# A change to a kernel

A Trainium2 kernel in raw Bass. Each change is traced through the code before it is run; then its result is given, and at the end why.

## The inputs

The reference program's inputs, by name, type and shape:

~~~text
L0_attn_x: float32 [8, 256, 128]
L0_attn_Wq: float32 [128, 128]
L0_attn_bq: float32 [128]
L0_attn_Wk: float32 [128, 128]
L0_attn_bk: float32 [128]
L0_attn_Wv: float32 [128, 128]
L0_attn_bv: float32 [128]
L0_attn_Wo: float32 [128, 128]
L0_attn_bo: float32 [128]
L0_ffn_wg: float32 [64, 128]
L0_ffn_shared_w1: float32 [768, 128]
L0_ffn_shared_w2: float32 [128, 384]
L0_ffn_expert_w1: float32 [64, 768, 128]
L0_ffn_expert_w2: float32 [64, 128, 384]
L1_attn_Wq: float32 [4, 128, 128]
L1_attn_bq: float32 [4, 128]
L1_attn_Wk: float32 [4, 128, 128]
L1_attn_bk: float32 [4, 128]
L1_attn_Wv: float32 [4, 128, 128]
L1_attn_bv: float32 [4, 128]
L1_attn_Wo: float32 [4, 128, 128]
L1_attn_bo: float32 [4, 128]
L1_attn_W1: float32 [4, 128, 512]
L1_attn_b1: float32 [4, 512]
L1_attn_W2: float32 [4, 512, 128]
L1_attn_b2: float32 [4, 128]
L1_attn_ln1_s: float32 [4, 128]
L1_attn_ln1_b: float32 [4, 128]
L1_attn_ln2_s: float32 [4, 128]
L1_attn_ln2_b: float32 [4, 128]
L1_attn_lnf_s: float32 [128]
L1_attn_lnf_b: float32 [128]
L1_ffn_w_router: float32 [128]
L1_ffn_w_block: float32 [128, 128]
~~~

## The kernel

This version passes the check below. Parts that the changes do not touch are left out, as marked.

~~~python
from contextlib import ExitStack
import numpy as np
import concourse.bass as bass
from concourse import mybir
ALU = mybir.AluOpType
ACT = mybir.ActivationFunctionType
AX = mybir.AxisListType
F32 = mybir.dt.float32
F16 = mybir.dt.float16
I32 = mybir.dt.int32
U32 = mybir.dt.uint32
P = 128
D = 128
# ... lines 14 to 16 left out
GT = 4
GROUP = GT * P
GROUPS = TOK // GROUP
HEADS, DH = 16, 8
NE, TOPK, CAP, FFN = 64, 8, 160, 384
FB = FFN // P
EG = 4
NEG = NE // EG
RA, RB = 32, 5
RING = 8
LAYERS, FF = 4, 512
FFB = FF // P
KEEP = int(SEQ * 0.75)
ARENA = 22528
EPS_LN, EPS_ATTN = 1e-5, 1e-6
ROUTED = D + NE
SKIP = 65536
C_HEAD = 0
C_SEL = C_HEAD + HEADS
C_ID = C_SEL + 32 * DH
C_CUM, C_ONES, C_TRI, C_A = (C_ID + P * k for k in range(1, 5))
C_B = C_A + RA * EG
# ... lines 39 to 45 stand in the diff
def constants():
# ... lines 47 to 54 stand in the diff
        s[:, 16 * (e % 2):16 * (e % 2) + 16] = c[:, C_HEAD:C_HEAD + HEADS]
    c[:, C_TRI:C_TRI + P] = r[:, None] < r[None, :]
    c[:, C_CUM:C_CUM + P] = r[:, None] <= r[None, :]
    c[:, C_A:C_A + RA * EG] = np.arange(RA * EG)[None, :] // EG
    c[:, C_B:C_B + RB * EG] = np.arange(RB * EG)[None, :] // EG - BIAS // RA
    c[:, C_ONES:C_ONES + P] = 1.0
    half = D // 2
    freq = np.exp(np.arange(half, dtype=np.float32) * np.float32(-np.log(10000.0) / (half - 1))).astype(np.float32)
    pos = (np.arange(SEQ, dtype=np.float32) + 1.0)[:, None] * freq[None, :]
    pe = np.concatenate([np.sin(pos), np.cos(pos)], axis=-1).astype(np.float32)
    c[:, C_PE:C_PE + 2 * D] = pe.reshape(2, P, D).transpose(1, 0, 2).reshape(P, 2 * D)
    c[:, C_EXP:C_EXP + EG] = (r[:, None] % EG) == np.arange(EG)[None, :]
    c[:, C_TOK:C_TOK + TILES] = r[:, None] + P * np.arange(TILES)[None, :] + 1.0
    for h in range(2):
        c[:, C_BEFORE + SEQ * h:C_BEFORE + SEQ * h + SEQ] = np.where(np.arange(SEQ)[None, :] < P * h + r[:, None],
                                                                     -np.finfo(np.float32).tiny, 0.0)
    return c
class Chain:
    def __init__(self, eng, sem):
        self.eng, self.sem, self.n, self.off = eng, sem, 0, 0
    def did(self, ins):
        ins.then_inc(self.sem, 1)
        self.n += 1
        return self.off + self.n
# ... lines 79 to 81 left out
        self.n0, self.per = self.n, per
# ... lines 83 to 87 left out
def program(nc, cst, xt0, xr0, l0w, l0p, l0r, bo0, l0s, ew, l1w, l1p, l1r, fin_r, mod_w, out):
    with ExitStack() as ctx:
# ... lines 90 to 92 left out
        def sem(name):
            if name not in sems:
                sems[name] = ctx.enter_context(nc.semaphore(name))
            return sems[name]
        bank = [ctx.enter_context(nc.psum_tensor(f"bank{i}", [P, 512], F32)) for i in range(8)]
        dispatch_dram = nc.dram_tensor("dispatch_rows", [TOK, ROUTED], F32).ap()
        returned_dram = nc.dram_tensor("returned_rows", [TOK * TOPK, D], F32).ap()
        C = sb("consts", [C_ALL])
        ident = C[:, C_ID:C_ID + P]
# ... lines 102 to 109 left out
        def carve(parts, at=0):
            made = {}
            for name, shape, dt in parts:
                n = int(np.prod(shape))
                words = n if dt != F16 else n // 2
                a = arena[:, at:at + words]
# ... lines 116 to 122 left out
                at += words
            assert at <= ARENA, at
            return made
        PRODS = 8
        A = carve([("xt", (TOK,), F32), ("w", (4 * P,), F32), ("z", (2, GT, 2 * D), F32), ("kp", (2, GT, D), F32),
                   ("ek", (GT, D), F32), ("q", (2, GROUP), F32), ("eq", (GROUP,), F32), ("rq", (GROUP,), F32),
                   ("kvp", (2, GT, DH * D), F32), ("prod", (4, GROUP), F32), ("kvm", (2, D), F32),
# ... lines 130 to 152 left out
        minus_one = sb("minus_one", [1])
# ... lines 154 to 159 left out
        carry = sb("carry", [2, NE], F16)
        index_parts = sb("index_parts", [2, 4, RB])
        route = small[:, 512:768]
        best8 = sb("best8", [TILES, 8])
        slots = sb("slots", [NEG, 2, RB])
        picked = sb("picked", [4, 2 * RB, EG])
        gather_all, scatter_all = sb("gather_all", [NEG, RB], U32), sb("scatter_all", [NEG, RB], U32)
        slot_gate = sb("slot_gate", [NEG, RB])
        picked_gate = sb("picked_gate", [RB, EG])
        TE = TILES * NE
# ... lines 170 to 181 stand in the diff
        late = [(a if len(a.shape) == 2 else a.rearrange("p i d -> p (i d)")) for a in late]
        layer_cols = sb("layer_cols", [LAYERS, LP])
        bq_up = sb("bq_up", [LAYERS])
        den1, rden1 = sb("den1", [2, GT, HEADS]), sb("rden1", [2, GT, HEADS])
        GOT, BACK = 8, 3
        got_at = [arena[:, at_mask:at_mask + RB * ROUTED], logits[:].rearrange("p i e -> p (i e)")[:, 0:RB * ROUTED],
                  gates[:].rearrange("p i e -> p (i e)")[:, 0:RB * ROUTED], small[:, 0:RB * ROUTED]]
        got_at += [arena[:, TILES * RA * EG // 2 * q:TILES * RA * EG // 2 * q + RB * ROUTED] for q in range(GOT - 4)]
        got = [a.rearrange("p (b c) -> p b c", c=ROUTED) for a in got_at]
        E = {"back": x1t[:, 0:BACK * RB * D].rearrange("p (u b c) -> p u b c", u=BACK, b=RB)}
        flat_hidden = hidden[:].rearrange("p a n -> p (a n)")
        at = 0
        for name, shape in (("xt", (2, EG, RB * RA)), ("yt", (2, RB, P)), ("silu", (2, FB * CAP)), ("prod", (2, FB * CAP))):
            n = int(np.prod(shape))
            E[name] = flat_hidden[:, at:at + n].rearrange("p (u n) -> p u n", u=2)
            if len(shape) == 3:
                E[name] = E[name].rearrange("p u (a b) -> p u a b", a=shape[1])
            at += n
        assert at <= 3 * FB * GROUP
# ... lines 201 to 203 left out
        def tiles(buf, g):
            return buf[:, GT * g:GT * (g + 1)]
        def cols(buf, g):
            return buf[:, bass.ds(g * GROUP, GROUP)]
        def bank3(b, n=P):
            return bank[b][:, 0:GT * n].rearrange("p (i n) -> p i n", n=n)
        def norm_stats(v, ch, kind, n, g, src, shifted=False):
            s = 2 * NORMS[kind][0] + g % 2
            for i in range(GT):
                k = ch.did(v.bn_stats(stats[:, s, i, :], src[:, i, :]))
            ch.after(k)
            v.sem_inc(sem("steps"))
            for i in range(GT):
                k = ch.did(v.bn_aggr(mv[:, s, i, :], stats[:, s, i, :]))
            ch.after(k)
            if shifted or kind in ("first", "second", "last"):
                v.tensor_scalar(neg_mean[:, s, :], mv[:, s, :, 0], -1.0, None, ALU.mult)
            v.tensor_scalar(veps[:, s, :], mv[:, s, :, 1], EPS_LN, None, ALU.add).then_inc(
# ... lines 222 to 228 left out
        def norm_shift(pool, kind, n, g):
# ... lines 230 to 232 left out
            pool.tensor_tensor(shift[:, s, :], neg_mean[:, s, :], rstd[:, s, :], ALU.mult).then_inc(
                sem(SHIFTS[kind][0]), 1)
        def norm_apply_scalar(act, kind, n, g, src, dst, done):
            s = 2 * NORMS[kind][0] + g % 2
            act.wait_ge(sem(SHIFTS[kind][0]), SHIFTS[kind][1] + n + 1)
            for i in range(GT):
                ins = act.activation(dst[:, i, :], src[:, i, :], ACT.Identity, bias=shift[:, s, i:i + 1],
                                     scale=rstd[:, s, i:i + 1])
            ins.then_inc(sem(done), 1)
        def norm_apply(v, kind, n, g, src, dst, done):
# ... lines 243 to 245 left out
            for i in range(GT):
                ins = v.tensor_scalar(dst[:, i, :], src[:, i, :], mv[:, s, i, 0:1], rstd[:, s, i:i + 1],
                                      ALU.subtract, ALU.mult)
# ... lines 249 to 251 left out
        def tiles_at(buf, g):
            return buf[:, bass.ds(g * GT, GT), :]
# ... lines 254 to 256 left out
        at = LW
        lrows = flat_ring[:, at:at + 4 * LAYERS * D].rearrange("p (l n) -> p l n", l=LAYERS)
        at += 4 * LAYERS * D
        mod_sb, fin_rows = flat_ring[:, at:at + 2 * D], flat_ring[:, at + 2 * D:at + 4 * D]
        at += 4 * D
        scores = flat_ring[:, at:at + 2 * GROUP].rearrange("p (s n) -> p s n", s=2)
        at += 2 * GROUP
        at_spare = at
        spare = [hidden[:].rearrange("p a n -> p (a n)")[:, TOPK * D * k:TOPK * D * (k + 1)] for k in range(4)]
        spare += [flat_ring[:, at + TOPK * D * k:at + TOPK * D * (k + 1)] for k in range(4)]
# ... lines 267 to 290 left out
                for j in range(GROUPS):
                    slot(l * GROUPS + (j - 1), GROUPS - 1 + j, l)
            if body:
                body(None)
            slot(ITEMS - 1, ITEMS - 1, 1)
            tail()
        def item(k, back):
            return 0 <= k - back < ITEMS
        def layer_of(l, k, back):
            return l + ((k - back) // GROUPS - 1)
# ... lines 301 to 307 stand in the diff
        xt, w0 = A["xt"], A["w"]
        W_Q, W_K, W_O = 0, P, 3 * P
        head = C[:, C_HEAD:C_HEAD + HEADS]
        E_ORDER = (0, 2, 4, 6, 1, 3, 5, 7)
        CUMS = 1 + DH
        BY_V = 2
        TAKEN = 3.0e38
        minus_top, top_sum, inv_sum = route[:, 0:16], route[:, 16:32], route[:, 32:48]
        best_exp = route[:, 64:192].rearrange("p (i k) -> p i k", k=TOPK)
        taken = route[:, 192:256]
        def hidden_banks(m):
# ... lines 319 to 324 left out
        def group_of(buf, g):
            return buf[:, GT * NE * g:GT * NE * g + GT * NE]
        def key_value_parts(g, odd, t):
            out = A["kvp"][:, g % 2, t, :].rearrange("p (e o h d) -> p o e h d", o=2, h=HEADS, d=DH)[:, odd]
            kp = A["kp"][:, g % 2, t, :].rearrange("p (h d) -> p h d", d=DH)
            val = A["z"][:, g % 2, t, D:2 * D].rearrange("p (e o h) -> p o e h", o=2, h=HEADS)[:, odd]
            return (out, kp.unsqueeze(1).to_broadcast([P, DH // 2, HEADS, DH]),
                    val.unsqueeze(3).to_broadcast([P, DH // 2, HEADS, DH]))
# ... lines 333 to 340 left out
        def _(sp):
# ... lines 342 to 345 left out
            sp.dma_start(C[:, 0:C_BLK], cst[:, 0:C_BLK]).then_inc(sem("first_consts_in"), 16)
# ... lines 347 to 351 left out
            sp.dma_start(C[:, C_BLK:], cst[:, C_BLK:]).then_inc(sem("consts_in"), 16)
# ... lines 353 to 358 left out
            rows = dispatch_dram.rearrange("(i p) c -> p i c", p=P)
            for g in range(GROUPS):
                sp.wait_ge(sem("x1_ready"), g + 1)
                sp.dma_start(rows[:, GT * g:GT * g + GT, 0:D], tiles(x1, g)).then_inc(sem("rows_out"), 16)
                if g:
                    sp.wait_ge(sem("gates_ready"), g)
                    sp.dma_start(rows[:, GT * (g - 1):GT * g, D:ROUTED], tiles(gates, g - 1)).then_inc(sem("rows_out"), 16)
            sp.wait_ge(sem("gates_ready"), GROUPS)
            sp.dma_start(rows[:, GT * (GROUPS - 1):, D:ROUTED], tiles(gates, GROUPS - 1)).then_inc(sem("rows_out"), 16)
# ... lines 368 to 373 left out
            sp.dma_start(lrows, l1r.rearrange("l a d -> l (a d)").partition_broadcast(P)).then_inc(sem("rows_in"), 16)
# ... lines 375 to 384 left out
            with sp.Fori(1, LAYERS) as l:
                w = l1w[bass.ds(l, 1)].rearrange("a p n -> (a p) n")
# ... lines 387 to 399 left out
        def _(pe):
            cum, ones = C[:, C_CUM:C_CUM + P], C[:, C_ONES:C_ONES + P]
            tile_of = lambda t: slice(P * t, P * t + P)
# ... lines 403 to 426 left out
            def sum_keys(g):
# ... lines 428 to 430 left out
                to = bank[3 + CUMS * g % 3]
                for t in range(GT):
                    if t % 2:
                        pe.matmul(to[:, tile_of(t)], A["kp"][:, g % 2, t - 1, :], ones, start=True, stop=False)
                    mm = pe.matmul(to[:, tile_of(t)], A["kp"][:, g % 2, t, :], cum, start=(t % 2 == 0), stop=True)
# ... lines 436 to 448 left out
            def first_state(g):
# ... lines 450 to 453 left out
                for b in range(2):
                    mm = pe.matmul(bank[1][:, P * b:P * b + P], A["kp"][:, g % 2, 2 * b, :],
                                   A["z"][:, g % 2, 2 * b, D:2 * D], start=True, stop=True)
                mm.then_inc(sem("state0_mm"), 1)
            def denominators(g):
# ... lines 459 to 463 left out
                for t in range(GT):
                    mm = pe.matmul(bank[0][:, HEADS * t:HEADS * t + HEADS],
                                   product_of(CUMS * g)[:, tile_of(t)], head, start=True, stop=True)
                mm.then_inc(sem("sums_mm"), 1)
            def sum_heads(g, half):
# ... lines 469 to 472 left out
                for i in range(4 * half, 4 * half + 4):
                    e = E_ORDER[i]
                    j = e // 2
                    mm = pe.matmul(bank[6][32 * j:32 * j + 32, :], C[:, C_SEL + 32 * e:C_SEL + 32 * e + 32],
                                   product_of(CUMS * g + 1 + i), start=(half == 0), stop=(half == 1))
                mm.then_inc(sem("sums_mm"), 1)
            def add_state(g):
                pe.wait_ge(sem("kvm0_ready"), g + 1)
                for b in range(2):
                    pe.matmul(bank[6][:, tile_of(2 * b + 1)], A["kvm"][:, b, :], A["q"][:, g % 2, tile_of(2 * b + 1)],
# ... lines 483 to 489 left out
            def attention_out(g, to):
# ... lines 491 to 493 left out
                if to == 7 and g >= 2:
                    pe.wait_ge(sem("rank_read"), g - 1)
                if to == 1:
                    pe.wait_ge(sem("inv_den_ready"), g + 1)
                for t in range(GT):
                    mm = pe.matmul(bank[to][:, tile_of(t)], A["ant"][:, tile_of(t)], w0[:, W_O:W_O + P],
# ... lines 500 to 524 left out
            def ranks(g):
# ... lines 526 to 533 left out
                wide = lambda row, n: row.unsqueeze(1).to_broadcast([P, n, NE])
# ... lines 535 to 612 left out
            def find_slots(call):
# ... lines 614 to 617 left out
                for k, q in enumerate(FOUND[call]):
                    pe.wait_ge(sem("one_hots_ready"), 2 * q + 2)
                    for u in range(2):
                        at = 2 * RB * EG * (2 * k + u)
                        lo = EG * (2 * q + u)
                        for i in range(TILES):
                            mm = pe.matmul(slot_bank(call)[:, at:at + 2 * RB * EG], a16[:, 2 * q + u, i, :],
# ... lines 625 to 659 left out
            def expert_hidden(n):
                for part in (1, 0):
                    for f in range(FB):
                        mm = pe.matmul(bank[2 * (n % 2) + part][:, CAP * f:CAP * f + CAP],
                                       ring[:, n % RING, P * (FB * part + f):P * (FB * part + f) + P],
# ... lines 665 to 751 left out
                for h in range(2):
                    for t in range(2):
                        mm = pe.matmul(bank[3 + h][:, 2 * D * t:2 * D * t + 2 * D],
                                       B["ht"][:, g, P * (2 * h + t):P * (2 * h + t) + P], w_qkv[:, P:3 * P],
                                       start=True, stop=True)
                    mm.then_inc(sem("kv1_mm"), 1)
            def sum_kv(n, k, g):
                pe.wait_ge(sem("kp_ready"), n + 1)
                if k == 0:
                    pe.wait_ge(sem("base_ready"), GROUPS)
# ... lines 762 to 777 stand in the diff
                if k >= 1:
                    pe.wait_ge(sem("at_ready"), n)
                turn(B["h"][:, g], 1, "turned2")
            def output(n, k, g, l):
                pe.wait_ge(sem("wo_then_o_in"), 16 * (l + 2))
                pe.wait_ge(sem("at_ready"), n + 1)
                if k < 2:
                    pe.wait_ge(sem("q1_ready"), n + 1)
                elif k < ITEMS - 1:
                    pe.wait_ge(sem("q1_ready"), n + 2)
                else:
# ... lines 789 to 850 left out
            def sum_processed(g):
                if g >= 2:
                    pe.wait_ge(sem(f"var{NORMS['last'][0]}_ready"), NORMS["last"][1] + g - 1)
                for part, done in ((tiles(state, g).rearrange("p i d -> p (i d)"), "x3_ready"), (B["q"][:, g], "gelu_ready")):
                    pe.wait_ge(sem(done), g + 1)
                    mm = pe.matmul(bank[3 + g % 2][:], ident, part, start=(done == "x3_ready"), stop=(done == "gelu_ready"))
# ... lines 857 to 943 left out
        def _(act):
            def parts_of_q(g):
# ... lines 946 to 948 left out
                act.activation(A["eq"], bank[0][:], ACT.Exp, bias=l0ps[:, 0:1])
                act.activation(A["rq"], bank[0][:], ACT.Relu, bias=l0ps[:, 0:1]).then_inc(sem("q_parts"), 1)
            def exp_of_k(g):
# ... lines 952 to 954 left out
                act.activation(A["ek"], A["z"][:, g % 2, :, 0:D], ACT.Exp, bias=minus_one[:]).then_inc(sem("ek0_ready"), 1)
            def widen_denominators(g):
# ... lines 957 to 959 left out
                act.activation(A["wide"].rearrange("p i (e h) -> p i e h", h=HEADS),
                               rden[:, g % 2].rearrange("p (i h) -> p i h", h=HEADS).unsqueeze(2).to_broadcast(
                                   [P, GT, DH, HEADS]), ACT.Copy).then_inc(sem("wide_ready"), 1)
# ... lines 963 to 973 left out
            def exp_gates(g):
                act.wait_ge(sem("best_ready"), g + 1)
                act.wait_ge(sem("logits_ready"), g + 1)
                act.activation(tiles(best_exp, g), tiles(best_exp, g), ACT.Exp).then_inc(sem("best_exp_ready"), 1)
                for i in range(GT * g, GT * g + GT):
                    ins = act.activation(gates[:, i, :], logits[:, i, :], ACT.Exp, bias=minus_top[:, i:i + 1])
# ... lines 980 to 1000 left out
            for made, at, n in ((tri16, C_TRI, P), (ones16, C_ONES, P), (a_code, C_A, RA * EG)):
                ins = act.activation(made[:], C[:, at:at + n], ACT.Copy)
            ins.then_inc(sem("codes_ready"), 1)
            for g in range(GROUPS):
# ... lines 1005 to 1019 left out
                if g == 1:
                    act.activation(b_code[:].rearrange("p (b q e) -> p b q e", b=RB, e=EG),
                                   C[:, C_B:C_B + RB * EG].rearrange("p (b e) -> p b e", e=EG).unsqueeze(2).to_broadcast(
                                       [P, RB, NEG, EG]), ACT.Copy)
                    act.activation(token16.rearrange("p (i e) -> p i e", e=NE),
                                   C[:, C_TOK:C_TOK + TILES].unsqueeze(2).to_broadcast([P, TILES, NE]),
# ... lines 1026 to 1031 left out
            act.activation(route[:, 63:64], minus_one[:], ACT.Exp)
# ... lines 1033 to 1064 left out
            def norm1_columns(n, g, l):
                act.wait_ge(sem("turned1"), n + 1)
                act.sem_inc(sem("steps"))
                act.activation(B["ht"][:, g], bank[0][:], ACT.Identity, bias=layer_col(l, 2),
                               scale=layer_col(l, 1)).then_inc(sem("ht_ready"), 1)
            def exp_q(n, k, g, l):
                act.wait_ge(sem("q1_mm"), n + 1)
                if k >= 2:
                    act.wait_ge(sem("q1_ready"), n - 1)
                act.sem_inc(sem("steps"))
                act.activation(B["eq"][:, g % 2], bank[2][:], ACT.Exp, bias=layer_col(l, 0)).then_inc(
                    sem("eq_ready"), 1)
            def exp_k(n, k, g):
# ... lines 1078 to 1084 stand in the diff
                act.activation(B["ht"][:, g], bank[1][:], ACT.Copy).then_inc(sem("at_ready"), 1)
            def apply_norm2(n, g):
                norm_apply_scalar(act, "norm2", n, g, tiles(state, g), B["h"][:, g], "h2_ready")
            def center_first():
                norm_apply_scalar(act, "final", 0, 0, tiles(state, 0), B["h"][:, 0], "centered")
            def norm2_columns(n, g, l):
                act.wait_ge(sem("turned3"), n + 1)
                act.sem_inc(sem("steps"))
                act.activation(B["ht"][:, g], bank[0][:], ACT.Identity, bias=layer_col(l, 4),
                               scale=layer_col(l, 3)).then_inc(sem("h2t_ready"), 1)
            def relus(n, g, l, which=range(FFB)):
                for f in which:
                    act.wait_ge(sem("up_mm"), FFB * n + f + 1)
                    act.sem_inc(sem("steps"))
                    act.activation(B["relu"][:, g % 2, f], bank[(3, 4, 6, 7)[f]][:], ACT.Relu,
                                   bias=layer_col(l, 5 + f)).then_inc(sem("relu_ready"), 1)
# ... lines 1101 to 1117 left out
            def twice(g):
                act.activation(B["kp"][:, g], tiles(state, g), ACT.Copy, scale=2.0).then_inc(sem("twice_ready"), 1)
# ... lines 1120 to 1132 left out
            def tail():
# ... lines 1134 to 1166 left out
                for f in range(GROUPS):
                    norm_apply_scalar(act, "last", f, f, B["kp"][:, f], B["h"][:, f], "out_ready")
# ... lines 1169 to 1172 left out
            def fill():
                act.activation(B["ek"][:, 0, 0, 0:1], minus_one[:], ACT.Exp)
# ... lines 1175 to 1197 left out
        def _(pool):
            pool.memset(zeros[:], 0.0).then_inc(sem("zeros_ready"), 1)
            pool.memset(minus_one[:], -1.0).then_inc(sem("minus_one_ready"), 1)
# ... lines 1201 to 1206 left out
            pool.indirect_dma_start(bo_bc[:], None, bo0[:, :],
                                    bass.IndirectOffsetOnAxis(ap=zeros[:, 0:1].bitcast(U32), axis=0)).then_inc(
                sem("bo_in"), 16)
            def key_values(g, odd, which):
                for t in which:
                    pool.tensor_tensor(*key_value_parts(g, odd, t), ALU.mult).then_inc(sem("kvp_ready"), 1)
            def add_bias(g):
# ... lines 1214 to 1216 left out
                pool.tensor_tensor(tiles(xr, g), tiles(xr, g), bo_bc[:].unsqueeze(1).to_broadcast([P, GT, D]),
                                   ALU.add).then_inc(sem("xr_ready"), 1)
# ... lines 1219 to 1234 left out
            def gather_block(Q, b):
# ... lines 1236 to 1240 left out
                pool.indirect_dma_start(got[Q % GOT][:, b, :], None, dispatch_dram[:, :],
                                        bass.IndirectOffsetOnAxis(ap=gather_all[:, Q, b:b + 1], axis=0)).then_inc(
                    sem(f"gathered{Q % GOT}"), 16)
            def scatter_block(Q, b):
                if b in (FIRST[0], REST[0]):
                    pool.wait_ge(sem("back_read"), 2 * Q + (1 if b in FIRST else 2))
                pool.indirect_dma_start(returned_dram[:, :],
                                        bass.IndirectOffsetOnAxis(ap=scatter_all[:, Q, b:b + 1], axis=0),
# ... lines 1249 to 1271 left out
            def row_of(l, k):
                return lrows[:, bass.ds(l, 1), D * k:D * k + D].to_broadcast([P, GT, D])
            def add_bo(n, g, l):
                pool.wait_ge(sem("h1_ready"), n + 1)
                pool.sem_inc(sem("steps"))
                pool.tensor_tensor(tiles(plus, g), tiles(state, g), row_of(l, 2), ALU.add).then_inc(sem("plus_bo"), 1)
            def add_b2(n, g, l):
                pool.wait_ge(sem("mid_ready"), n + 1)
                pool.sem_inc(sem("steps"))
                pool.tensor_tensor(tiles(plus, g), tiles(state, g), row_of(l, 3), ALU.add).then_inc(sem("plus_b2"), 1)
# ... lines 1282 to 1312 left out
            def add_last_bias(g):
                pool.wait_ge(sem("xr_then_fin_in"), 32)
                pool.wait_ge(sem("x_ready"), g + 1)
                pool.tensor_tensor(tiles(x2, g), tiles(x2, g), fin_rows[:, D:2 * D].unsqueeze(1).to_broadcast([P, GT, D]),
                                   ALU.add).then_inc(sem("plus_lnf"), 1)
# ... lines 1318 to 1344 left out
        def _(v):
            ch = Chain(v, sem("vector_step"))
            v.wait_ge(sem("l0p_then_mod_in"), 32)
            ch.after(ch.did(v.tensor_scalar(kv_bias[:, 0:D], kv_bias[:, 0:D], 1.0, None, ALU.add)))
            def add_kv_bias(g):
# ... lines 1350 to 1352 left out
                for h in range(2):
                    v.wait_ge(sem("kv_mm"), 2 * g + h + 1)
                    v.tensor_tensor(A["z"][:, g % 2, 2 * h:2 * h + 2, :],
                                    bank[1 + h][:].rearrange("p (i n) -> p i n", i=2),
                                    kv_bias[:].unsqueeze(1).to_broadcast([P, 2, 2 * D]), ALU.add).then_inc(
                        sem("z0_ready"), 1)
            def query(g):
# ... lines 1360 to 1362 left out
                v.scalar_tensor_tensor(A["q"][:, g % 2], A["eq"], 1.0, A["rq"], ALU.min, ALU.add).then_inc(
                    sem("q0_ready"), 1)
            def key(g):
# ... lines 1366 to 1369 left out
                v.scalar_tensor_tensor(A["kp"][:, g % 2], A["ek"], 1.0, A["z"][:, g % 2, :, 0:D], ALU.min,
                                       ALU.max).then_inc(sem("kp0_ready"), 1)
            def times_query(g, k):
# ... lines 1373 to 1377 left out
                v.tensor_tensor(product_of(c), bank[3 + c % 3][:], A["q"][:, g % 2], ALU.mult).then_inc(
                    sem("cum_read"), 1)
            def mask_state(g):
                v.wait_ge(sem("state0_mm"), g + 1)
                v.tensor_tensor(A["kvm"].rearrange("p b (e h) -> p b e h", h=HEADS),
                                bank[1][:, 0:2 * D].rearrange("p (b e h) -> p b e h", b=2, h=HEADS),
                                head.unsqueeze(1).unsqueeze(1).to_broadcast([P, 2, DH, HEADS]), ALU.mult).then_inc(
                    sem("kvm0_ready"), 1)
            def invert_denominators(g):
# ... lines 1387 to 1389 left out
                ch.after(ch.did(v.tensor_scalar(den[:, g % 2], bank[0][:, 0:GT * HEADS], EPS_ATTN, None, ALU.max)))
                v.reciprocal(rden[:, g % 2], den[:, g % 2]).then_inc(sem("rden_ready"), 1)
            def divide_first(g):
# ... lines 1393 to 1396 left out
                v.tensor_tensor(A["ant"], bank[6][:], A["inv"], ALU.mult).then_inc(sem("an_ready"), 1)
            def first_residual(g):
# ... lines 1399 to 1402 left out
                v.tensor_tensor(A["xs"], bank3(7 if g < GROUPS - 1 else 1), tiles(xr, g), ALU.add).then_inc(sem("xs_ready"), 1)
                v.wait_ge(sem("xs_ready"), g + 1)
                norm_stats(v, ch, "first", g, g, A["xs"])
            def best_of(g):
                v.wait_ge(sem("logits_ready"), g + 1)
                for i in range(GT * g, GT * g + GT):
                    k = ch.did(v.max(best8[:, i, :], logits[:, i, :]))
                ch.after(k)
                v.tensor_scalar(minus_top[:, GT * g:GT * g + GT], tiles(best8, g)[:, :, 0], -1.0, None, ALU.mult)
                v.tensor_tensor(tiles(best_exp, g), tiles(best8, g), tiles(best8, g)[:, :, 0:1].to_broadcast([P, GT, TOPK]),
                                ALU.subtract).then_inc(sem("best_ready"), 1)
            def masks_of(g):
                for t in range(GT):
                    k = ch.did(v.match_replace(replaced[:, t, :], best8[:, GT * g + t, :], logits[:, GT * g + t, :], TAKEN))
# ... lines 1417 to 1419 left out
            def places_of(g):
# ... lines 1421 to 1424 left out
                v.tensor_tensor_scan(group_of(place16, g), new_token[:], mask, 0.0, ALU.mult, ALU.add)
                if g < GROUPS - 1:
                    if g >= 2:
                        v.wait_ge(sem("rank_mm"), g)
                    ch.after(ch.did(v.tensor_reduce(taken, mask.rearrange("p (i e) -> p e i", i=GT), AX.X, ALU.add)))
                    if g:
                        ins = v.tensor_tensor(carry[:, (g + 1) % 2, :], taken, carry[:, g % 2, :], ALU.add)
# ... lines 1432 to 1434 left out
            def invert_sums(g):
                v.wait_ge(sem("best_exp_ready"), g + 1)
                ch.after(ch.did(v.tensor_reduce(top_sum[:, GT * g:GT * g + GT], tiles(best_exp, g), AX.X, ALU.add)))
                ch.after(ch.did(v.tensor_scalar(top_sum[:, GT * g:GT * g + GT], top_sum[:, GT * g:GT * g + GT],
                                                float(np.finfo(np.float32).eps), None, ALU.max)))
                v.reciprocal(inv_sum[:, GT * g:GT * g + GT], top_sum[:, GT * g:GT * g + GT]).then_inc(
                    sem("inv_sum_ready"), 1)
            def split_ranks(g):
# ... lines 1443 to 1446 left out
                v.scalar_tensor_tensor(group_of(logits_i, g), bank[7][:, 0:GT * NE], -float(BIAS), group_of(R["mask"], g),
                                       ALU.add, ALU.mult).then_inc(sem("rank_read"), 1)
                v.wait_ge(sem("rank_read"), g + 1)
                k = ch.did(v.tensor_scalar(low_bits, group_of(logits_i, g), RA - 1, None, ALU.bitwise_and))
# ... lines 1451 to 1453 left out
                ch.after(ch.did(v.tensor_copy(group_of(ai16, g), low_bits)))
# ... lines 1455 to 1459 left out
            for t in range(GT - BY_V, GT):
                v.tensor_tensor(*key_value_parts(0, 0, t), ALU.mult).then_inc(sem("kvp_v_ready"), 1)
# ... lines 1462 to 1496 left out
            def shared_product(m):
                v.wait_ge(sem("hidden_read"), m + 1)
                v.tensor_tensor(hidden[:, m, :], bank[hidden_banks(m)[1]][:], hidden[:, m, :], ALU.mult).then_inc(
# ... lines 1500 to 1506 left out
            own = C[:, C_EXP:C_EXP + EG]
            KNOWN = GT * (GROUPS - 1)
            def low_table(Q, first=0, last=TILES):
                n = last - first
                ins = v.tensor_tensor(a_out[:, Q, first:last],
                                      a_in[:, first:last, EG * Q:EG * Q + EG].unsqueeze(2).to_broadcast([P, n, RA, EG]),
                                      codes_a.unsqueeze(1).to_broadcast([P, n, RA, EG]), ALU.is_equal)
                if last == TILES:
                    ins.then_inc(sem("one_hots_ready"), 1)
            def high_tables(first, last, low=0, high=TILES):
                es, n = slice(EG * first, EG * last), EG * (last - first)
                ts = slice(low, high)
                wide = [P, RB, high - low, n]
                hit = b_out[:, 0:RB, ts, es]
                ch.after(ch.did(v.tensor_tensor(hit, b_in[:, ts, es].unsqueeze(1).to_broadcast(wide),
                                                codes_b[:, :, es].unsqueeze(2).to_broadcast(wide), ALU.is_equal)))
                ch.after(ch.did(v.tensor_tensor(b_out[:, RB:2 * RB, ts, es], hit,
                                                place[:, ts, es].unsqueeze(1).to_broadcast(wide), ALU.mult)))
                ch.after(ch.did(v.tensor_tensor(hit, hit, token[:, ts, es].unsqueeze(1).to_broadcast(wide), ALU.mult)))
            def indices(call):
                n = 2 * len(FOUND[call])
                qs = slice(2 * FOUND[call][0], 2 * FOUND[call][0] + n)
                v.wait_ge(sem("slots_mm"), call + 1)
                v.tensor_tensor(picked[:, 0:n], slot_bank(call)[:, 0:2 * RB * EG * n].rearrange(
                    "p (u b e) -> p u b e", u=n, e=EG), own.unsqueeze(1).unsqueeze(1).to_broadcast([P, n, 2 * RB, EG]),
                    ALU.mult).then_inc(sem("slots_read"), 1)
                v.wait_ge(sem("slots_read"), call + 1)
                ch.after(ch.did(v.tensor_reduce(slots[:, qs].rearrange("p g t b -> p g (t b)"), picked[:, 0:n], AX.X,
                                                ALU.add)))
                tok1, place1 = slots[:, qs, 0, :], slots[:, qs, 1, :]
                t8, pad = (index_parts[:, h, 0:n] for h in range(2))
                v.tensor_scalar(gather_all[:, qs], tok1, -1.0, 0.0, ALU.add, ALU.max)
                v.scalar_tensor_tensor(t8, tok1, float(TOPK), place1, ALU.mult, ALU.add)
                ch.after(ch.did(v.tensor_scalar(pad, tok1, 0.0, float(SKIP + TOPK + 1), ALU.is_equal, ALU.mult)))
                v.scalar_tensor_tensor(scatter_all[:, qs], t8, -float(TOPK + 1), pad, ALU.add, ALU.add).then_inc(
# ... lines 1542 to 1582 left out
            def gates_of(Q):
                v.tensor_tensor(picked_gate[:], got[Q % GOT][:, :, D + EG * Q:D + EG * Q + EG],
                                own.unsqueeze(1).to_broadcast([P, RB, EG]), ALU.mult).then_inc(sem("picked_gates"), 1)
                v.wait_ge(sem("picked_gates"), Q + 1)
                v.tensor_reduce(slot_gate[:, Q, :], picked_gate[:], AX.X, ALU.add).then_inc(sem("slot_gate_ready"), 1)
            def product(n):
                v.wait_ge(sem("silu_ready"), n + 1)
                v.tensor_tensor(E["prod"][:, n % 2, :], bank[2 * (n % 2)][:, 0:FB * CAP], E["silu"][:, n % 2, :],
                                ALU.mult).then_inc(sem("prod_g_ready"), 1)
            def rows_back(Q, c):
# ... lines 1593 to 1599 left out
                v.tensor_tensor(E["back"][:, Q % BACK, blocks[0]:blocks[0] + nb, :],
                                bank[6 if c else 7][:, 0:P * nb].rearrange("p (b d) -> p b d", d=D),
                                gate.unsqueeze(2).to_broadcast([P, nb, D]), ALU.mult).then_inc(sem("back_read"), 1)
# ... lines 1603 to 1624 left out
            def add_base(g):
                if g < SOON:
                    v.wait_ge(sem("shared_ready"), g + 1)
                    rows = tiles(shared, g)
                else:
                    v.wait_ge(sem("shared_mm"), g + 1)
                    rows = bank3(4 + g % 2)
                v.tensor_tensor(tiles(shared, g), rows, tiles(x1, g), ALU.add).then_inc(sem("base_ready"), 1)
            def late_product(m):
                v.wait_ge(sem("hidden_read"), m + 1)
                v.tensor_tensor(late[m - FB * SOON], bank[2 * (m % 2)][:], late[m - FB * SOON], ALU.mult).then_inc(
                    sem("hidden_ready"), 1)
            for g in range(SOON):
                add_base(g)
            for m in range(FB * SOON, FB * GROUPS):
                late_product(m)
            v.wait_ge(sem("consts_in"), 16)
# ... lines 1642 to 1648 stand in the diff
                    ch.after(ch.did(v.tensor_tensor(rows[:, :, 0:width], rows[:, :, 0:width],
                                                    rows[:, :, width:2 * width], ALU.add)))
                return ch.did(v.tensor_tensor(H[:, g, first:first + count, :], rows[:, :, 0:D], rows[:, :, D:2 * D], ALU.add))
            def add_tiles(g, first, count):
                landed, n = returned_in(GT * g + first)
                v.wait_ge(landed, n)
                return add_rows(g, first, count)
            def add_to_base(g, first, count, rows):
                return ch.did(v.tensor_tensor(H[:, g, first:first + count], rows,
                                              tiles(shared, g)[:, first:first + count], ALU.add))
            def collect_first(k):
                v.wait_ge(sem("base_ready"), 1)
                ch.after(k)
                add_to_base(0, 0, 3, H[:, 0, 0:3])
                v.wait_ge(sem("rows_summed"), 1)
                ch.after(add_to_base(0, 3, 1, bank3(0)[:, 3:4]))
                norm_stats(v, ch, "combine", 0, 0, H[:, 0])
            def collect_second(k):
                v.wait_ge(sem("base_ready"), 2)
                ch.after(k)
                add_to_base(1, 0, 2, H[:, 1, 0:2])
                v.wait_ge(sem("rows_summed"), 3)
                ch.after(add_to_base(1, 2, 2, bank3(6)[:, 2:4]))
                norm_stats(v, ch, "combine", 1, 1, H[:, 1], shifted=True)
# ... lines 1673 to 1680 left out
            def combine_stats(g, k):
                ch.after(k)
                norm_stats(v, ch, "combine", g, g, H[:, g], shifted=True)
            def begin_state(g):
                if g == 0:
                    norm_apply(v, "combine", g, g, H[:, g], tiles(x2, g), "x2_ready")
                v.wait_ge(sem("x2_ready"), g + 1)
                for h in range(2):
                    ins = v.scalar_tensor_tensor(state[:, GT * g + 2 * h:GT * g + 2 * h + 2, :],
                                                 x2[:, GT * g + 2 * h:GT * g + 2 * h + 2, :], root_d, pe_rows,
                                                 ALU.mult, ALU.add)
                ins.then_inc(sem("x_ready"), 1)
# ... lines 1693 to 1701 stand in the diff
                v.scalar_tensor_tensor(B["q"][:, g], bank[2][:], bq_up[:, bass.ds(l, 1)], B["eq"][:, g % 2], ALU.add,
# ... lines 1703 to 1731 stand in the diff
                v.wait_ge(sem("plus_bo"), n + 1)
                v.tensor_tensor(tiles(state, g), bank3(2), tiles(plus, g), ALU.add).then_inc(sem("mid_ready"), 1)
            def residual2(n, g):
                v.wait_ge(sem("down_mm"), n + 1)
                v.wait_ge(sem("plus_b2"), n + 1)
                v.tensor_tensor(tiles(state, g), bank3(5), tiles(plus, g), ALU.add).then_inc(sem("x_ready"), 1)
            def stats_final(f):
                v.wait_ge(sem("x_ready"), ITEMS + f + 1)
                norm_stats(v, ch, "final", f, f, tiles(state, f), shifted=(f == 0))
            def scale_and_shift_first():
                v.wait_ge(sem("xr_then_fin_in"), 32)
                v.wait_ge(sem("centered"), 1)
                ch.after(ch.did(v.tensor_tensor(H[:, 0], H[:, 0], fin_rows[:, 0:D].unsqueeze(1).to_broadcast([P, GT, D]),
                                                ALU.mult)))
                v.wait_ge(sem("plus_lnf"), 1)
                return ch.did(v.tensor_tensor(H[:, 0], H[:, 0], tiles(x2, 0), ALU.add))
            def scale_final(g):
                b = 2 * NORMS["final"][0] + g % 2
                for t in range(GT):
                    k = ch.did(v.scalar_tensor_tensor(H[:, g, t, :], tiles(state, g)[:, t, :], mv[:, b, t, 0:1],
                                                      fin_rows[:, 0:D], ALU.subtract, ALU.mult))
                return k
            def shift_final(g, scaled):
# ... lines 1755 to 1758 left out
                for t in range(GT):
                    k = ch.did(v.scalar_tensor_tensor(H[:, g, t, :], H[:, g, t, :], rstd[:, b, t:t + 1],
                                                      tiles(x2, g)[:, t, :], ALU.mult, ALU.add))
                return k
            def stats_second(g, shifted):
# ... lines 1764 to 1766 left out
                norm_stats(v, ch, "second", g, g, H[:, g])
            before = C[:, C_BEFORE:C_BEFORE + 2 * SEQ].rearrange("p (h n) -> p h n", h=2)
            junk = B["ek"].rearrange("p s i d -> p (s i d)")
            def choose(g):
                v.wait_ge(sem("own_ready"), g + 1)
                for t in range(GT):
                    i = GT * g + t
                    k = ch.did(v.scalar_tensor_tensor(junk[:, SEQ * t:SEQ * t + SEQ],
# ... lines 1775 to 1778 left out
                gs = slice(GT * g, GT * g + GT)
                v.tensor_scalar(chosen_m[:, gs], place_s[:, gs], float(KEEP), None, ALU.is_lt).then_inc(sem("chosen"), 1)
            def blend(g):
# ... lines 1782 to 1787 left out
                k = ch.did(v.copy_predicated(B["kp"][:, g], chosen_m[:, GT * g:GT * g + GT].bitcast(U32).unsqueeze(
                    2).to_broadcast([P, GT, D]), gl))
                ch.after(k)
                norm_stats(v, ch, "last", g, g, B["kp"][:, g])
# ... lines 1792 to 1794 left out
            def apply_norm1(n, g):
                norm_apply(v, "norm1", n, g, tiles(state, g), H[:, g], "h1_ready")
            def apply_norm2(n, g):
                norm_apply(v, "norm2", n, g, tiles(state, g), H[:, g], "h2_ready")
# ... lines 1799 to 1866 left out
                shifted = shift_final(2, scale_final(2))
                stats_second(2, shifted)
                residual2(last, g)
                choose(0)
                stats_final(3)
                shifted = shift_final(3, scale_final(3))
                stats_second(3, shifted)
                blend(0)
                for f in range(1, GROUPS):
                    choose(f)
                    blend(f)
# ... lines 1878 to 1884 stand in the diff
            ch.after(ch.did(v.tensor_scalar(lrows[:, :, 0:D], lrows[:, :, 0:D], 1.0, None, ALU.add)))
            steps = GROUPS * (2 * 2 * GT + 1 + 3)
            def body(l):
                if l is None:
                    ch.end_loop(LAYERS - 1)
                else:
                    ch.loop(l - 1, steps)
            pipeline(v, fill, slot, tail, body)
def pack(inputs):
    a = {k: np.asarray(v) for k, v in inputs.items()}
    c = np.ascontiguousarray
    x = a["L0_attn_x"].reshape(TOK, D)
    by_value = lambda m: m.reshape(-1, HEADS, DH).transpose(0, 2, 1).reshape(-1, D)
    wv, bv = by_value(a["L0_attn_Wv"].T), by_value(a["L0_attn_bv"])[0]
    wo = a["L0_attn_Wo"].T.reshape(HEADS, DH, D).transpose(1, 0, 2).reshape(D, D)
# ... lines 1900 to 1905 left out
    return {
# ... lines 1907 to 1909 left out
        "l0w": c(np.concatenate([a["L0_attn_Wq"].T, a["L0_attn_Wk"].T, wv, wo], axis=1)),
        "l0p": c(a["L0_attn_bq"][:, None]),
        "l0r": c(np.concatenate([a["L0_attn_bk"], bv])),
        "bo0": c(a["L0_attn_bo"][None, :]),
        "l0s": c(np.concatenate([a["L0_ffn_wg"].T, a["L0_ffn_shared_w1"].T, sw2], axis=1)),
        "ew": c(np.concatenate([w1, w2], axis=2)),
        "l1w": c(np.concatenate([a["L1_attn_Wq"], a["L1_attn_Wk"], a["L1_attn_Wv"], a["L1_attn_Wo"],
                                 a["L1_attn_W1"], lw2], axis=2)),
        "l1p": c(np.concatenate(cols + [b1], axis=2).transpose(1, 0, 2)),
        "l1r": c(np.stack([a["L1_attn_bk"], a["L1_attn_bv"], a["L1_attn_bo"], a["L1_attn_b2"]], axis=1)),
        "fin_r": c(np.stack([a["L1_attn_lnf_s"], a["L1_attn_lnf_b"]])),
        "mod_w": c(np.concatenate([np.repeat(a["L1_ffn_w_router"][:, None], P, axis=1), a["L1_ffn_w_block"]], axis=1)),
    }
def kernel(**inputs):
# ... lines 1924 to 1932 left out
    return np.ascontiguousarray(got.transpose(1, 0, 2).reshape(BATCH, SEQ, D))
~~~

## The check

Each version is built for the chip and then run in the instruction-level simulator with its race detector on. The run must end, and the outputs must be finite and agree with the reference within bounds. A version can fail by a data race, a semaphore race, a deadlock, NaN or inf, wrong values, a read of memory that it has not written, or a refusal by the build. The simulator fills memory that was never written with NaN and refuses most reads of bytes that still belong to an earlier tile.

## Change 1, to the kernel above

~~~diff
--- before.py
+++ after.py
@@ -39,7 +39,7 @@
 C_TOK = C_B + RB * EG
 C_EXP = C_TOK + TILES
 C_BLK = C_EXP + EG
-C_PE = C_BLK + P
+C_PE = C_BLK + P // 2
 C_BEFORE = C_PE + 2 * D
 C_ALL = C_BEFORE + 2 * SEQ
 BIAS = 4096
@@ -47,8 +47,7 @@
     c = np.zeros((P, C_ALL), np.float32)
     r = np.arange(P)
     c[:, C_ID:C_ID + P] = np.eye(P)
-    same_head = (r[:, None] // DH) == (r[None, :] // DH)
-    c[:, C_BLK:C_BLK + P] = same_head
+    c[:, C_BLK:C_BLK + P // 2] = (r[:, None] % (P // 2) // DH) == (np.arange(P // 2)[None, :] // DH)
     c[:, C_HEAD:C_HEAD + HEADS] = (r[:, None] // DH) == np.arange(HEADS)[None, :]
     for e in range(DH):
         s = c[:, C_SEL + 32 * e:C_SEL + 32 * e + 32]
@@ -170,12 +169,14 @@
         R = carve([("a", (NEG, TILES, RA * EG), F16), ("b", (2 * RB, TE), F16), ("mask", (TE,), F16)])
         at_mask = (RA * TE + 2 * RB * TE) // 2
         ai16, bi16 = zeros[:, 0:TE // 2].bitcast(F16), zeros[:, TE // 2:TE].bitcast(F16)
-        Z = 2 * D + 1
+        QUAD, HALF = P // 4, P // 2
+        Z = 2 * D // QUAD * (QUAD + 1)
+        KV = HALF + HEADS // 2
         LW, LP = 12 * P, 9
         at_relu = ARENA - (2 * FFB * GROUP + 2 * TOPK * D)
         B = carve([("h", (GROUPS, GT, D), F32), ("ht", (GROUPS, GROUP), F32), ("q", (GROUPS, GROUP), F32),
                    ("z", (GROUPS, GT * Z), F32), ("kp", (GROUPS, GT, D), F32), ("eq", (2, GROUP), F32),
-                   ("ek", (2, GT, D), F32), ("kvm", (GROUPS, 2 * (D + HEADS)), F32)])
+                   ("ek", (2, GT, D), F32), ("kvm", (GROUPS, 2 * KV), F32)])
         B.update(carve([("relu", (2, FFB, GROUP), F32)], at_relu))
         SOON = 2
         late = [B["kp"][:, m] for m in range(GROUPS)] + [B["eq"][:, m] for m in range(2)]
@@ -301,7 +302,11 @@
         def layer_col(l, k):
             return layer_cols[:, bass.ds(l, 1), k:k + 1].rearrange("p a n -> p (a n)")
         def zrow(g):
-            return B["z"][:, g].rearrange("p (i n) -> p i n", n=Z)
+            return B["z"][:, g].rearrange("p (v i b n) -> p v i b n", v=2, i=GT, n=QUAD + 1)
+        def key_blocks(buf):
+            return buf.rearrange("p i (b n) -> p (i b) n", n=QUAD)
+        def key_blocks_in(g):
+            return zrow(g)[:, 0, :, :, 0:QUAD].rearrange("p i b n -> p (i b) n")
         def kvm(g):
             return B["kvm"][:, g].rearrange("p (b n) -> p b n", b=2)
         logits_i = logits[:].rearrange("p i e -> p (i e)").bitcast(I32)
@@ -762,16 +767,23 @@
                 elif k >= 2:
                     pe.wait_ge(sem("x_ready"), n + 2 if k < ITEMS - 1 else ITEMS + 1)
                 for t in range(GT):
-                    mm = pe.matmul(bank[5][:, (D + 1) * (t // 2):(D + 1) * (t // 2 + 1)], B["kp"][:, g, t, :],
-                                   zrow(g)[:, t, D:Z], start=(t % 2 == 0), stop=(t % 2 == 1))
+                    for j in range(P // QUAD):
+                        mm = pe.matmul(bank[5][QUAD * j:QUAD * j + QUAD, (QUAD + 1) * (t // 2):(QUAD + 1) * (t // 2 + 1)],
+                                       B["kp"][:, g, t, QUAD * j:QUAD * j + QUAD], zrow(g)[:, 1, t, j, :],
+                                       start=(t % 2 == 0), stop=(t % 2 == 1))
                 mm.then_inc(sem("kvsum_mm"), 1)
             def attend(n, k, g):
                 pe.wait_ge(sem("kvm_ready"), n + 1)
                 if k >= 2:
                     pe.wait_ge(sem("relu_ready"), FFB * (n - 1))
-                for t in range(GT):
-                    mm = pe.matmul(bank[6 + t // 2][:, (D + HEADS) * (t % 2):(D + HEADS) * (t % 2 + 1)],
-                                   B["q"][:, g, P * t:P * t + P], kvm(g)[:, t // 2, :], start=True, stop=True)
+                pe.sem_inc(sem("steps"))
+                for t in range(GT):
+                    for to in range(2):
+                        for part in range(2):
+                            rows = slice(HALF * part, HALF * part + HALF)
+                            at = P * t + HALF * to
+                            mm = pe.matmul(bank[6 + part][HALF * to:HALF * to + HALF, KV * t:KV * t + KV],
+                                           B["q"][rows, g, at:at + HALF], kvm(g)[rows, t // 2, :], start=True, stop=True)
                 mm.then_inc(sem("num_mm"), 1)
             def turn_attention(n, k, g):
                 pe.wait_ge(sem("an1_ready"), n + 1)
@@ -1078,7 +1090,7 @@
                 act.wait_ge(sem("z_ready"), 2 * (n + 1))
                 if k >= 2:
                     act.wait_ge(sem("kp_ready"), n - 1)
-                act.activation(B["ek"][:, g % 2], zrow(g)[:, :, 0:D], ACT.Exp, bias=minus_one[:]).then_inc(
+                act.activation(key_blocks(B["ek"][:, g % 2]), key_blocks_in(g), ACT.Exp, bias=minus_one[:]).then_inc(
                     sem("ek_ready"), 1)
             def attention_columns(n, g):
                 act.wait_ge(sem("turned2"), n + 1)
@@ -1642,7 +1654,7 @@
             H = B["h"]
             pe_rows = C[:, C_PE:C_PE + 2 * D].rearrange("p (s d) -> p s d", s=2)
             root_d = float(np.float32(np.sqrt(np.float32(D))))
-            blk = C[:, C_BLK:C_BLK + P]
+            blk = C[:, C_BLK:C_BLK + HALF]
             def add_rows(g, first, count):
                 rows = spare_rows(g, first, count)
                 for width in (4 * D, 2 * D):
@@ -1693,9 +1705,10 @@
             def features(n, g, l):
                 for h in range(2):
                     v.wait_ge(sem("kv1_mm"), 2 * n + h + 1)
-                    v.tensor_tensor(zrow(g)[:, 2 * h:2 * h + 2, 0:2 * D],
-                                    bank[3 + h][:].rearrange("p (i n) -> p i n", i=2),
-                                    lrows[:, bass.ds(l, 1), 0:2 * D].to_broadcast([P, 2, 2 * D]), ALU.add).then_inc(
+                    v.tensor_tensor(zrow(g)[:, :, 2 * h:2 * h + 2, :, 0:QUAD],
+                                    bank[3 + h][:].rearrange("p (i v b n) -> p v i b n", i=2, v=2, n=QUAD),
+                                    lrows[:, bass.ds(l, 1), 0:2 * D].rearrange("p a (v b n) -> p v a b n", v=2, n=QUAD)
+                                    .to_broadcast([P, 2, 2, D // QUAD, QUAD]), ALU.add).then_inc(
                         sem("z_ready"), 1)
                 v.wait_ge(sem("eq_ready"), n + 1)
                 ch.after(ch.did(v.tensor_scalar(B["eq"][:, g % 2], B["eq"][:, g % 2], 1.0, None, ALU.min)))
@@ -1703,29 +1716,32 @@
                                        ALU.max).then_inc(sem("q1_ready"), 1)
             def features_k(n, g):
                 v.wait_ge(sem("ek_ready"), n + 1)
-                v.scalar_tensor_tensor(B["kp"][:, g], B["ek"][:, g % 2], 1.0, zrow(g)[:, :, 0:D], ALU.min,
-                                       ALU.max).then_inc(sem("kp_ready"), 1)
+                v.scalar_tensor_tensor(key_blocks(B["kp"][:, g]), key_blocks(B["ek"][:, g % 2]), 1.0,
+                                       key_blocks_in(g), ALU.min, ALU.max).then_inc(sem("kp_ready"), 1)
             def mask_kv(n, g):
                 v.wait_ge(sem("kvsum_mm"), n + 1)
-                kvs = bank[5][:, 0:2 * (D + 1)].rearrange("p (b n) -> p b n", b=2)
-                v.tensor_tensor(kvm(g)[:, :, 0:D], kvs[:, :, 0:D], blk.unsqueeze(1).to_broadcast([P, 2, D]), ALU.mult)
-                v.tensor_tensor(kvm(g)[:, :, D:D + HEADS], head.unsqueeze(1).to_broadcast([P, 2, HEADS]),
-                                kvs[:, :, D:D + 1].to_broadcast([P, 2, HEADS]), ALU.mult).then_inc(
+                kvs = bank[5][:, 0:2 * (QUAD + 1)].rearrange("p (b n) -> p b n", b=2)
+                out = kvm(g)[:, :, 0:HALF].rearrange("p b (o n) -> p b o n", o=2)
+                v.tensor_tensor(out, kvs[:, :, 0:QUAD].unsqueeze(2).to_broadcast([P, 2, 2, QUAD]),
+                                blk.rearrange("p (o n) -> p o n", o=2).unsqueeze(1).to_broadcast([P, 2, 2, QUAD]), ALU.mult)
+                v.tensor_tensor(kvm(g)[:, :, HALF:KV],
+                                blk.rearrange("p (h d) -> p h d", d=DH)[:, :, 0].unsqueeze(1).to_broadcast([P, 2, HEADS // 2]),
+                                kvs[:, :, QUAD:QUAD + 1].to_broadcast([P, 2, HEADS // 2]), ALU.mult).then_inc(
                     sem("kvm_ready"), 1)
             def divide(n, g):
                 s = g % 2
                 v.wait_ge(sem("num_mm"), n + 1)
-                parts = [bank[6 + h][:, 0:2 * (D + HEADS)].rearrange("p (i n) -> p i n", i=2) for h in range(2)]
+                parts = [bank[6 + h][:, 0:GT * KV].rearrange("p (i n) -> p i n", n=KV) for h in range(2)]
+                heads = [slice(HEADS // 2 * h, HEADS // 2 * h + HEADS // 2) for h in range(2)]
                 for h in range(2):
-                    k = ch.did(v.tensor_scalar(den1[:, s, 2 * h:2 * h + 2, :], parts[h][:, :, D:D + HEADS],
-                                               EPS_ATTN, None, ALU.add))
+                    k = ch.did(v.tensor_scalar(den1[:, s, :, heads[h]], parts[h][:, :, HALF:KV], EPS_ATTN, None, ALU.add))
                 ch.after(k)
                 ch.after(ch.did(v.reciprocal(rden1[:, s], den1[:, s])))
                 for h in range(2):
                     ins = v.tensor_tensor(
-                        H[:, g, 2 * h:2 * h + 2, :].rearrange("p i (h d) -> p i h d", d=DH),
-                        parts[h][:, :, 0:D].rearrange("p i (h d) -> p i h d", d=DH),
-                        rden1[:, s, 2 * h:2 * h + 2, :].unsqueeze(3).to_broadcast([P, 2, HEADS, DH]), ALU.mult)
+                        H[:, g, :, HALF * h:HALF * h + HALF].rearrange("p i (h d) -> p i h d", d=DH),
+                        parts[h][:, :, 0:HALF].rearrange("p i (h d) -> p i h d", d=DH),
+                        rden1[:, s, :, heads[h]].unsqueeze(3).to_broadcast([P, GT, HEADS // 2, DH]), ALU.mult)
                 ins.then_inc(sem("an1_ready"), 1)
             def residual1(n, g):
                 v.wait_ge(sem("out1_mm"), n + 1)
@@ -1878,7 +1894,7 @@
             for u in range(BACK):
                 v.wait_ge(sem(f"scattered{u}"), 16 * RB * len(range(u, NEG, BACK)))
             for g in range(GROUPS):
-                v.memset(zrow(g)[:, :, 2 * D:Z], 1.0)
+                v.memset(zrow(g)[:, 1, :, :, QUAD:], 1.0)
             v.wait_ge(sem("cols_in"), 16)
             v.wait_ge(sem("rows_in"), 16)
             v.tensor_scalar(bq_up[:], layer_cols[:, :, 0], 1.0, None, ALU.add)
~~~

### Trace

**Step 1. Hunks in order.**
- Constants: `C_PE = C_BLK + P // 2`; the `C_BLK` block becomes 64 columns wide.
- Carving: `QUAD`=32, `HALF`=64, `Z`=2·128//32·33=264 (was 257), `KV`=64+8=72; `B["kvm"]` becomes (GROUPS, 144).
- Views: `zrow` becomes [P, v, i, b, 33]; `key_blocks` and `key_blocks_in` are new.
- PE `sum_kv`: 16 matmuls of 32 output partitions into bank 5.
- PE `attend`: a `sem_inc` on "steps" and 16 matmuls of 64 rows by 64 columns into banks 6 and 7.
- ACT `exp_k`: block views.
- DVE: `blk` is 64 wide; `features`, `features_k`, `mask_kv` and `divide` are rewritten.
- DVE memset of the ones column.

**Step 2. Constants.** `(r % 64 // 8) == (col // 8)` evaluates left to right, giving a [128, 64] block. The loads split at `C_BLK` by name, and `blk` stands in the second part. DVE has `v.wait_ge(sem("consts_in"), 16)` before its pipeline, which covers the new `blk` reads. The later offsets move together by name.

**Step 3. Arena addresses.** Do shifted buffers meet data they did not meet before? `TILES*NE` with four groups gives `TE`=1024 (the `TOK` line is left out; four groups match `late`, `LAYERS` and the bank use). In words: `h` 0–2048, `ht` to 4096, `q` to 6144, `z` 4·1056 to 10368, `kp` to 12416, `eq` to 13440, `ek` to 14464, `kvm` 576 to 15040. Formerly `z` ended at 10256 and `kvm` at 15440. `at_relu` is 22528−6144=16384, so nothing meets it.

`late` aliases `kp` and two `eq` slots on top of `R["a"]`, where each Q holds 1024 words. `kp` slots start at 10368, 10880, 11392 and 11904: they touch Q10, Q10–11, Q11, Q11–12. The old starts 10256, 10768, 11280 and 11792 touched the same sets. `eq` slots 12416–12928 and 12928–13440 touch Q12 and Q12–13, as did 12304–12816 and 12816–13328. Waits that release whole Q tables therefore still cover them. The gather buffers in the arena end at 3·1024+960=4032, below `z`, and the last starts at 21504, above it.

**Step 4. Is all of `z` that is read also written?** For one group the strides are v 528, i 132, b 33, n 1, total 1056 = GT·264. `features` writes n 0..31 of both v. The memset `zrow(g)[:, 1, :, :, QUAD:]` writes n=32 for v=1. The pad n=32 of v=0 stays unwritten. Readers: `key_blocks_in` takes `0:QUAD`, and `sum_kv` takes `zrow(g)[:, 1, t, j, :]`, all 33 columns of v=1. No reader touches the unwritten pad. The memset follows the "scattered" waits, and its range ends at 10368, where `kp` begins, so `late` data are untouched.

**Step 5. Operand ranks.** `features` names [P, 2, 2, 4, 32], four free dimensions, on `tensor_tensor`, while the Trainium skill's page on DVE scalar operands gives `s3s3d3_tt` three 3-D patterns. Does each operand fit?
- Output: i 132 = 4·33, so (i b) merges into 8 steps of 33, leaving v, 8, 32: three.
- PSUM input: v 128, i 256, and (b n) is one run of 128: three.
- Rows: v 128, i 0, run of 128: three.

Each fits once adjacent dimensions are merged, with 512 elements every time. Whether the builder merges before encoding is not in the printed lines, so this stays a risk rather than a fault. The other operands are within three: `mask_kv` [2, 2, 32], `divide` [4, 8, 8], `exp_k` and `features_k` [16, 32] (i stride 132 = 4·33 makes `(i b)` legal), memset [4, 4, 1].

The features content holds: the bank column order is K then V, so v=0 is keys and v=1 values, four blocks of 32 each.

**Step 6. `sum_kv` written bits.** Quadrant j of bank 5 sees t=0 start on columns 0:33, t=1 accumulate, t=2 start on 33:66, t=3 accumulate. The t=2 start clears the quadrant's bits only after the first group has finished. The four quadrants interleave with groups open at once. Is that safe? The skill's PSUM page says the zero region is bank × written quadrants and that groups in different quadrants are independent; each write covers exactly 32 partitions. No partial sum is lost. The row group is the full 128 tokens in each, so these are column tiles only.

**Step 7. `attend` tiles.** For t=0: (to 0, part 0) reads rows 0–63 and writes bank 6 partitions 0–63; part 1 reads rows 64–127 and writes bank 7 partitions 0–63; to=1 uses partitions 64–127. At t=3 the columns are 216:288, under 512. Two row tiles of one tiling mode must not write one bank and quadrant at once: `bank[6 + part]` ties each row tile to its own bank, which closes the PSUM conflict. `lhsT` and `rhs` both start at `rows`. The increment sits on the last matmul, and the TensorE page has matmuls completing in program order even across tiles.

Previous readers of banks 6 and 7: the old loop also wrote both banks behind the same `kvm_ready` and `relu_ready` waits, and the new reads in `divide` wait for the same `num_mm`. The set of banks is unchanged, and so is the order on both queues. The added `pe.sem_inc(sem("steps"))` follows the form ACT and Pool use; no printed line waits on "steps".

**Step 8. `mask_kv` values.** Row r of bank 5 holds value channels 32·(r//32)+n and its key sum in column 32. The output column 32·o+n gets `kvs[r, n]` times `(r%64//8)==((32o+n)//8)`. Row 40: head 5 in the half, columns 40–47, hence o=1, n=8..15, value channels 40–47. Row 100: r%64=36, head 4, columns 32–39, n=0..7, channels 96–103, which is head 12. Right in both cases. Denominator columns: `blk[r, 8h]` selects h = r%64//8. All 72 columns are written, each operation has one PSUM input, and the increment on the second follows both in the DVE's FIFO.

**Step 9. `divide`.** `parts[h][:, :, 64:72]` is [P, 4, 8] into `den1[:, s, :, heads[h]]`; both halves fill all 16 heads before `ch.after(k)` and the reciprocal. `H` columns 64h..64h+63 take half h for every tile; token P·t+64·to+partition is the same row as before. `ch.did` counts remain two plus one here and one in `features`, so `steps = GROUPS * (2 * 2 * GT + 1 + 3)` still holds.

**Step 10. DVE ordering.** `features_k` reads its own `z` writes after `ek_ready`, which ACT raises after waiting on `z_ready`; that chain is intact. `kp` and `ek` use the same slots as before, only viewed in blocks of 32.

**Step 11. Weighing.** No race, count error or wrong index follows from the printed lines. The riskiest new access is the pair of row tiles in `attend`, closed by `bank[6 + part]`. The remaining doubt is a build refusal of the four-dimensional `features` operands, should they not be merged. The forecast is a pass.

Verdict before the run: it passes the check (chance of passing: 75 in 100).

### Result

The version passed the check. It also gave the right result on a Trainium2 chip.

## Why change 1 passed

A near version was refused by the build:

~~~text
AssertionError: scalar_tensor_tensor: in1 lowers to [[22528, 128], [264, 4], [33, 4], [1, 32]], which has 3 free dimensions of more than one element; the compiler back end takes at most two besides the partition dimension (contiguous dimensions merge: slice or rearrange the operand so that they do, or issue one scalar_tensor_tensor per outer index) (the compiler back end: "ScalarTensorTensor instruction requires 2D or 3D inputs")
  line 1906, in _: pipeline(v, fill, slot, tail, body)
  line 289, in pipeline: fill()
  line 1825, in fill: features_k(0, 0)
  line 1717, in features_k: v.scalar_tensor_tensor(key_blocks(B["kp"][:, g]), key_blocks(B["ek"][:, g % 2]), 1.0,
~~~

From that version to this one (the hunks that bear on the fault; 4 others are left out):

~~~diff
--- before.py
+++ after.py
@@ -304,7 +303,9 @@
             return layer_cols[:, bass.ds(l, 1), k:k + 1].rearrange("p a n -> p (a n)")
         def zrow(g):
-            return B["z"][:, g].rearrange("p (i b n) -> p i b n", b=ZB, n=QUAD + 1)
+            return B["z"][:, g].rearrange("p (v i b n) -> p v i b n", v=2, i=GT, n=QUAD + 1)
         def key_blocks(buf):
-            return buf.rearrange("p i (b n) -> p i b n", n=QUAD)
+            return buf.rearrange("p i (b n) -> p (i b) n", n=QUAD)
+        def key_blocks_in(g):
+            return zrow(g)[:, 0, :, :, 0:QUAD].rearrange("p i b n -> p (i b) n")
         def kvm(g):
             return B["kvm"][:, g].rearrange("p (b n) -> p b n", b=2)
@@ -769,5 +770,5 @@
                     for j in range(P // QUAD):
                         mm = pe.matmul(bank[5][QUAD * j:QUAD * j + QUAD, (QUAD + 1) * (t // 2):(QUAD + 1) * (t // 2 + 1)],
-                                       B["kp"][:, g, t, QUAD * j:QUAD * j + QUAD], zrow(g)[:, t, ZB // 2 + j, :],
+                                       B["kp"][:, g, t, QUAD * j:QUAD * j + QUAD], zrow(g)[:, 1, t, j, :],
                                        start=(t % 2 == 0), stop=(t % 2 == 1))
                 mm.then_inc(sem("kvsum_mm"), 1)
@@ -1716,5 +1718,5 @@
                 v.wait_ge(sem("ek_ready"), n + 1)
                 v.scalar_tensor_tensor(key_blocks(B["kp"][:, g]), key_blocks(B["ek"][:, g % 2]), 1.0,
-                                       zrow(g)[:, :, 0:ZB // 2, 0:QUAD], ALU.min, ALU.max).then_inc(sem("kp_ready"), 1)
+                                       key_blocks_in(g), ALU.min, ALU.max).then_inc(sem("kp_ready"), 1)
             def mask_kv(n, g):
                 v.wait_ge(sem("kvsum_mm"), n + 1)
@@ -1893,5 +1895,5 @@
                 v.wait_ge(sem(f"scattered{u}"), 16 * RB * len(range(u, NEG, BACK)))
             for g in range(GROUPS):
-                v.memset(zrow(g)[:, :, ZB // 2:, QUAD:], 1.0)
+                v.memset(zrow(g)[:, 1, :, :, QUAD:], 1.0)
             v.wait_ge(sem("cols_in"), 16)
             v.wait_ge(sem("rows_in"), 16)
~~~

The line most easily broken is `features_k`, a `scalar_tensor_tensor` whose `in1` is the key half of `z`. The rule comes from the message: at most two free dimensions of more than one element besides the partition dimension, after contiguous dimensions merge.

The near version laid a row out as `"p (i b n) -> p i b n"` with `b=ZB`, so one tile's eight blocks of 33 lay together. Its `zrow(g)[:, :, 0:ZB // 2, 0:QUAD]` lowers to `[264, 4], [33, 4], [1, 32]`: the tile step 264 is not 4·33, nothing merges, and three dimensions remain. The build refused it at that call.

Here `"p (v i b n) -> p v i b n"` puts keys and values in separate halves. Inside the key half the tile step is 4·33 = 132, so `"p i b n -> p (i b) n"` gives [33, 16], [1, 32], which is two. `key_blocks` makes the `kp` and `ek` operands blocks of the same shape, 16 by 32.

`sum_kv` and the memset follow the new layout, `zrow(g)[:, 1, t, j, :]` and `zrow(g)[:, 1, :, :, QUAD:]`, so the ones column lies where the matmul reads it. The version passed the check and gave the right result on the chip.

The trace in hindsight. The trace's pass rests mainly on steps 4 to 8. Step 5 saw the deciding merge, "i stride 132 = 4·33 makes `(i b)` legal", but tested `features_k` only against "within three", taken from a `tensor_tensor` layout; for `scalar_tensor_tensor` the limit is two, and [16, 32] meets it.

Step 3 is false at "`kvm` at 15440": the old end is 14352 + 4·288 = 15504. Its conclusion stands.

Step 3 also assumed four groups and wait coverage from left-out lines. Step 7's order for banks 6 and 7 rests partly on such lines too. The pass settles step 11's doubt: the builder accepted the four-dimensional `features` operands.

To carry over. When a padded block layout feeds `scalar_tensor_tensor`, write out each operand's steps and counts after merging and allow two free dimensions, not the three that fit `tensor_tensor`. Moving the dimension that is sliced outermost can leave the rest mergeable.
